# Start-up memsets of the running softmax state counted on the max_done, acc_done and total_done chain semaphores

A Trainium2 kernel in raw Bass, reviewed for correctness before it was run.

## The reference

~~~python
import numpy as np
import jax
import jax.numpy as jnp
def _softmax(x, axis=-1):
    return jax.nn.softmax(x, axis=axis)
def _gelu(x):
    return jax.nn.gelu(x, approximate=True)
def _silu(x):
    return jax.nn.silu(x)
def _sigmoid(x):
    return jax.nn.sigmoid(x)
def _layernorm(x, axis=-1, eps=1e-05):
    m = jnp.mean(x, axis=axis, keepdims=True)
    v = jnp.var(x, axis=axis, keepdims=True)
    return (x - m) / jnp.sqrt(v + eps)
def _scatter_add(tgt, idx, src, axis=0):
    return tgt.at[idx].add(src)
def _segment_sum(src, seg, n):
    return jax.ops.segment_sum(src, seg, n)
kernel_name = 'mk_perceiver_d1_seqx_r4_d71b80'
def setup_inputs(seed: int=0):
    np.random.seed(seed)
    _w = jnp.asarray
    def _rec_inputs():
        import jax
        import jax.numpy as jnp
        _rk = jax.random.key(seed)
        x = 7.22e-05 + 1 * jax.random.normal(jax.random.fold_in(_rk, 1), (1, 128, 256), jnp.float32)
        _lenS = 128 - jax.random.randint(jax.random.fold_in(_rk, 7), (1,), 0, max(1, 128 // 4) + 1, jnp.int32)
        _lenS2 = 12544 - jax.random.randint(jax.random.fold_in(_rk, 8), (1,), 0, max(1, 12544 // 4) + 1, jnp.int32)
        _ctx_1024P = jax.random.normal(jax.random.fold_in(_rk, 11), (1, 16, 256), jnp.float32)
        _ctx_1024c = jax.random.dirichlet(jax.random.fold_in(_rk, 511), 0.3 * jnp.ones((16,), jnp.float32), (1, 12544))
        _ctx_1024t = jnp.einsum('bsk,bkd->bsd', _ctx_1024c, _ctx_1024P)
        _ctx_1024t = _ctx_1024t * jax.lax.rsqrt(jnp.mean(jnp.square(_ctx_1024t)) + 1e-12) * 0.953939
        ctx_1024 = -0.000514642 + 1.00011 * (_ctx_1024t + 0.3 * jax.random.normal(jax.random.fold_in(_rk, 611), (1, 12544, 256), jnp.float32))
        return (x, ctx_1024)
    x, ctx_1024 = _rec_inputs()
    def _L0_xattn_setup():
        import jax, jax.numpy as jnp
        import numpy as np
        B, L_ENC, L_DEC, D = (16, 128, 128, 256)
        key = jax.random.key(seed)
        k1, k2, k3, k4, k5, k6 = jax.random.split(key, 6)
        encoder_hc = jax.random.normal(k1, (B, L_ENC, D), dtype=jnp.float32)
        decoder_hq = jax.random.normal(k2, (B, L_DEC, D), dtype=jnp.float32)
        w_sim = jax.random.normal(k3, (3 * D,), dtype=jnp.float32) * 0.02
        b_sim = jax.random.normal(k4, (1,), dtype=jnp.float32) * 0.02
        W_qv = jax.random.normal(k5, (4 * D, D), dtype=jnp.float32) * 0.02
        b_qv = jax.random.normal(k6, (D,), dtype=jnp.float32) * 0.02
        return {'encoder_hc': encoder_hc, 'decoder_hq': decoder_hq, 'w_sim': w_sim, 'b_sim': b_sim, 'W_qv': W_qv, 'b_qv': b_qv}
    _L0_xattn_all = _L0_xattn_setup()
    _L0_xattn_in = {k: v for k, v in _L0_xattn_all.items() if k in ('w_sim', 'b_sim', 'W_qv', 'b_qv')}
    del _L0_xattn_all
    def _L0_attn_setup():
        import math
        import jax, jax.numpy as jnp
        import numpy as np
        N_HEAD = 16
        def _rope_cos_sin(l, head_dim):
            scale = jnp.arange(0, head_dim, 2, dtype=jnp.float32)[:head_dim // 2]
            freqs = 1.0 / 10000.0 ** scale
            angles = jnp.arange(l, dtype=jnp.float32)[:, None] * freqs[None, :]
            return (jnp.cos(angles), jnp.sin(angles))
        def _rope_apply(x, cos, sin):
            b, l, h, hd = x.shape
            xp = x.astype(jnp.float32).reshape(b, l, h, hd // 2, 2)
            xr, xi = (xp[..., 0], xp[..., 1])
            c = cos[None, :, None, :]
            s = sin[None, :, None, :]
            out_r = xr * c - xi * s
            out_i = xr * s + xi * c
            out = jnp.stack([out_r, out_i], axis=-1).reshape(b, l, h, hd)
            return out.astype(x.dtype)
        key = jax.random.key(seed)
        ks = jax.random.split(key, 9)
        b, l, d = (2, 512, 256)
        sc = 1.0 / math.sqrt(d)
        inp = {'x': jax.random.normal(ks[0], (b, l, d), dtype=jnp.float32), 'Wq': jax.random.normal(ks[1], (d, d), dtype=jnp.float32) * sc, 'bq': jnp.zeros((d,), dtype=jnp.float32), 'Wk': jax.random.normal(ks[2], (d, d), dtype=jnp.float32) * sc, 'bk': jnp.zeros((d,), dtype=jnp.float32), 'Wv': jax.random.normal(ks[3], (d, d), dtype=jnp.float32) * sc, 'bv': jnp.zeros((d,), dtype=jnp.float32), 'Wo': jax.random.normal(ks[4], (d, d), dtype=jnp.float32) * sc, 'bo': jnp.zeros((d,), dtype=jnp.float32)}
        return inp
    _L0_attn_all = _L0_attn_setup()
    _L0_attn_in = {k: v for k, v in _L0_attn_all.items() if k in ('Wq', 'bq', 'Wk', 'bk', 'Wv', 'bv', 'Wo', 'bo')}
    del _L0_attn_all
    def _L0_ffn_setup():
        import jax, jax.numpy as jnp
        import numpy as np
        DIM = 256
        def _reference_tuple_inner(x, W_r, W_k, W_v, mu_r, mu_k):
            B, T, C = x.shape
            x_prev = jnp.concatenate([jnp.zeros((B, 1, C), x.dtype), x[:, :-1, :]], axis=1)
            xr = mu_r * x + (1.0 - mu_r) * x_prev
            xk = mu_k * x + (1.0 - mu_k) * x_prev
            r = jax.nn.sigmoid(jnp.einsum('btc,dc->btd', xr, W_r))
            k = jnp.einsum('btc,dc->btd', xk, W_k)
            k_act = jnp.square(jax.nn.relu(k))
            out = r * jnp.einsum('btc,dc->btd', k_act, W_v)
            new_state = x[:, -1, :]
            return (out, new_state)
        key = jax.random.key(seed)
        ks = jax.random.split(key, 6)
        B, T, C = (8, 512, DIM)
        x = jax.random.normal(ks[0], (B, T, C), dtype=jnp.float32)
        s = 1.0 / np.sqrt(C)
        W_r = jax.random.uniform(ks[1], (C, C), jnp.float32, -s, s)
        W_k = jax.random.uniform(ks[2], (C, C), jnp.float32, -s, s)
        W_v = jax.random.uniform(ks[3], (C, C), jnp.float32, -s, s)
        mu_r = jax.random.uniform(ks[4], (C,), jnp.float32)
        mu_k = jax.random.uniform(ks[5], (C,), jnp.float32)
        return {'x': x, 'W_r': W_r, 'W_k': W_k, 'W_v': W_v, 'mu_r': mu_r, 'mu_k': mu_k}
    _L0_ffn_all = _L0_ffn_setup()
    _L0_ffn_in = {k: v for k, v in _L0_ffn_all.items() if k in ('W_r', 'W_k', 'W_v', 'mu_r', 'mu_k')}
    del _L0_ffn_all
    return {'x': x, 'ctx_1024': ctx_1024, 'L0_xattn_w_sim': _L0_xattn_in['w_sim'], 'L0_xattn_b_sim': _L0_xattn_in['b_sim'], 'L0_xattn_W_qv': _L0_xattn_in['W_qv'], 'L0_xattn_b_qv': _L0_xattn_in['b_qv'], 'L0_attn_Wq': _L0_attn_in['Wq'], 'L0_attn_bq': _L0_attn_in['bq'], 'L0_attn_Wk': _L0_attn_in['Wk'], 'L0_attn_bk': _L0_attn_in['bk'], 'L0_attn_Wv': _L0_attn_in['Wv'], 'L0_attn_bv': _L0_attn_in['bv'], 'L0_attn_Wo': _L0_attn_in['Wo'], 'L0_attn_bo': _L0_attn_in['bo'], 'L0_ffn_W_r': _L0_ffn_in['W_r'], 'L0_ffn_W_k': _L0_ffn_in['W_k'], 'L0_ffn_W_v': _L0_ffn_in['W_v'], 'L0_ffn_mu_r': _L0_ffn_in['mu_r'], 'L0_ffn_mu_k': _L0_ffn_in['mu_k']}
def reference(x, ctx_1024, L0_xattn_w_sim, L0_xattn_b_sim, L0_xattn_W_qv, L0_xattn_b_qv, L0_attn_Wq, L0_attn_bq, L0_attn_Wk, L0_attn_bk, L0_attn_Wv, L0_attn_bv, L0_attn_Wo, L0_attn_bo, L0_ffn_W_r, L0_ffn_W_k, L0_ffn_W_v, L0_ffn_mu_r, L0_ffn_mu_k):
    import jax
    import jax.numpy as jnp
    def _L0_xattn_ref(encoder_hc, decoder_hq, w_sim, b_sim, W_qv, b_qv):
        import jax, jax.numpy as jnp
        import numpy as np
        B, L_ENC, L_DEC, D = (16, 128, 128, 256)
        d = encoder_hc.shape[-1]
        w1, w2, w3 = (w_sim[:d], w_sim[d:2 * d], w_sim[2 * d:])
        Sim = (encoder_hc @ w1)[:, :, None] + (decoder_hq @ w2)[:, None, :] + jnp.einsum('bid,bjd->bij', encoder_hc * w3, decoder_hq) + b_sim[0]
        A = jax.nn.softmax(Sim, axis=2)
        hq_hat = jnp.einsum('bij,bjd->bid', A, decoder_hq)
        Batt = jax.nn.softmax(jnp.max(Sim, axis=2), axis=1)
        hc_bar = jnp.einsum('bi,bid->bd', Batt, encoder_hc)[:, None, :]
        hc_hat = jnp.broadcast_to(hc_bar, encoder_hc.shape)
        feats = jnp.concatenate([encoder_hc, hq_hat, encoder_hc * hq_hat, encoder_hc * hc_hat], axis=-1)
        hcq = feats @ W_qv + b_qv
        return hcq
    def _L0_attn_ref(x, Wq, bq, Wk, bk, Wv, bv, Wo, bo):
        import math
        import jax, jax.numpy as jnp
        import numpy as np
        N_HEAD = 16
        def _rope_cos_sin(l, head_dim):
            scale = jnp.arange(0, head_dim, 2, dtype=jnp.float32)[:head_dim // 2]
            freqs = 1.0 / 10000.0 ** scale
            angles = jnp.arange(l, dtype=jnp.float32)[:, None] * freqs[None, :]
            return (jnp.cos(angles), jnp.sin(angles))
        def _rope_apply(x, cos, sin):
            b, l, h, hd = x.shape
            xp = x.astype(jnp.float32).reshape(b, l, h, hd // 2, 2)
            xr, xi = (xp[..., 0], xp[..., 1])
            c = cos[None, :, None, :]
            s = sin[None, :, None, :]
            out_r = xr * c - xi * s
            out_i = xr * s + xi * c
            out = jnp.stack([out_r, out_i], axis=-1).reshape(b, l, h, hd)
            return out.astype(x.dtype)
        b, l, d = x.shape
        h = N_HEAD
        hd = d // h
        q = (x @ Wq + bq).reshape(b, l, h, hd)
        k = (x @ Wk + bk).reshape(b, l, h, hd)
        v = (x @ Wv + bv).reshape(b, l, h, hd)
        cos, sin = _rope_cos_sin(l, hd)
        q = _rope_apply(q, cos, sin)
        k = _rope_apply(k, cos, sin)
        score = jnp.einsum('blhd,bmhd->bhlm', q, k) / math.sqrt(hd)
        ctx = jnp.einsum('bhlm,bmhd->blhd', score, v).reshape(b, l, d)
        return ctx @ Wo + bo
    def _L0_ffn_ref(x, W_r, W_k, W_v, mu_r, mu_k):
        import jax, jax.numpy as jnp
        import numpy as np
        DIM = 256
        def _reference_tuple_inner(x, W_r, W_k, W_v, mu_r, mu_k):
            B, T, C = x.shape
            x_prev = jnp.concatenate([jnp.zeros((B, 1, C), x.dtype), x[:, :-1, :]], axis=1)
            xr = mu_r * x + (1.0 - mu_r) * x_prev
            xk = mu_k * x + (1.0 - mu_k) * x_prev
            r = jax.nn.sigmoid(jnp.einsum('btc,dc->btd', xr, W_r))
            k = jnp.einsum('btc,dc->btd', xk, W_k)
            k_act = jnp.square(jax.nn.relu(k))
            out = r * jnp.einsum('btc,dc->btd', k_act, W_v)
            new_state = x[:, -1, :]
            return (out, new_state)
        return _reference_tuple_inner(x, W_r, W_k, W_v, mu_r, mu_k)[0]
    x = x + _L0_xattn_ref(_layernorm(x, axis=-1), ctx_1024, L0_xattn_w_sim, L0_xattn_b_sim, L0_xattn_W_qv, L0_xattn_b_qv)
    x = x + _L0_attn_ref(_layernorm(x, axis=-1), L0_attn_Wq, L0_attn_bq, L0_attn_Wk, L0_attn_bk, L0_attn_Wv, L0_attn_bv, L0_attn_Wo, L0_attn_bo)
    x = x + _L0_ffn_ref(_layernorm(x, axis=-1), L0_ffn_W_r, L0_ffn_W_k, L0_ffn_W_v, L0_ffn_mu_r, L0_ffn_mu_k)
    return x
_drawn_inputs = setup_inputs
def setup_inputs(seed=0):
    import zlib
    import numpy as np
    out = dict(_drawn_inputs(seed))
    spreads = {'L0_attn_bq': (0.0, 0.1),
     'L0_attn_bk': (0.0, 0.1),
     'L0_attn_bv': (0.0, 0.1),
     'L0_attn_bo': (0.0, 2.0)}
    factors = {'L0_ffn_W_r': 8.0,
     'L0_ffn_W_k': 8.0,
     'L0_ffn_W_v': 8.0,
     'L0_ffn_mu_r': 8.0,
     'L0_ffn_mu_k': 8.0}
    for name, (base, spread) in spreads.items():
        noise = np.random.default_rng([zlib.crc32(name.encode()), seed]).standard_normal(out[name].shape)
        drawn = base * np.exp(spread * noise) if base else spread * noise
        out[name] = jnp.asarray(drawn.astype(out[name].dtype))
    for name, factor in factors.items():
        out[name] = (out[name] * factor).astype(out[name].dtype)
    return out
~~~

## The kernel before

This version passed the check below.

~~~python
from contextlib import ExitStack
import numpy as np
import concourse.bass as bass
from concourse import mybir
P = 128
F32 = mybir.dt.float32
F32R = mybir.dt.float32r
BF16 = mybir.dt.bfloat16
ALU = mybir.AluOpType
ACT = mybir.ActivationFunctionType
AX_X = mybir.AxisListType.X
L = 128
D = 256
DH = D // P
HEADS = 16
HEAD_D = D // HEADS
S = 12544
TILES = 4
CHUNK = TILES * P
RING = 4
FULL = S // CHUNK
LAST_TILES = (S - FULL * CHUNK) // P
CHUNKS = FULL + 1
LOOPED = (FULL - RING) // RING * RING
EPS = 1e-5
GATE_FLOOR = -87.0
FAR_BELOW = 3.0e38
WB_QV = 0
WB_QK = 4 * DH
WB_V = WB_QK + 2 * DH
WB_O = WB_V + DH
WB_FK = WB_O + DH
WB_FR = WB_FK + DH
WB_FV = WB_FR + DH
WB = WB_FV + DH
VC_W1, VC_W2, VC_W3, VC_MUR, VC_MUK = (DH * n for n in range(5))
BR_QV, BR_O, BR_Q, BR_V, BR_SIM = 0, D, 2 * D, 4 * D, 5 * D
BR = 5 * D + 1
C_ID, C_MASK, C_ONES, C_COS = 0, P, 2 * P, 3 * P
C_SIN = C_COS + 2 * D
C_ALL = C_SIN + 2 * D
def build(nc, x, ctx_in, weights_in, vec_in, bias_in, const_in, out):
    ctx_full = ctx_in[0:FULL * CHUNK, :].rearrange("(k p t) d -> k p (t d)", p=P, t=TILES)
    ctx_last = ctx_in[FULL * CHUNK:S, :].rearrange("(p t) d -> p (t d)", t=LAST_TILES)
    with ExitStack() as stack:
        def sb(name, shape, dt=F32):
            return stack.enter_context(nc.sbuf_tensor(name, shape, dt))
        def ps(name, shape, dt=F32):
            return stack.enter_context(nc.psum_tensor(name, shape, dt))
        def sem(name):
            return stack.enter_context(nc.semaphore(name))
        const = sb("const", [P, C_ALL])
        ident = const[:, C_ID:C_ID + P]
        block_mask = const[:, C_MASK:C_MASK + P]
        ones = const[:, C_ONES:C_ONES + P]
        rope_cos = const[:, C_COS:C_COS + 2 * D]
        rope_sin = const[:, C_SIN:C_SIN + 2 * D]
        w = sb("w", [P, WB, D])
        vec = sb("vec", [P, 5 * DH])
        bias = sb("bias", [1, BR])
        x_sb = sb("x_sb", [P, D])
        ctx_rows = sb("ctx_rows", [P, RING, TILES, D])
        ctx_high = sb("ctx_high", [P, 2, DH, CHUNK], F32R)
        ctx_low = sb("ctx_low", [P, 2, DH, CHUNK], F32R)
        probs = sb("probs", [P, 2, CHUNK])
        probs_turned = sb("probs_turned", [P, 2, TILES, P])
        unused = sb("unused", [P, CHUNK], BF16)
        neg_max = sb("neg_max", [P, RING])
        rescale = sb("rescale", [P, RING])
        row_sum = sb("row_sum", [P, RING])
        acc = sb("acc", [P, D])
        total = sb("total", [P, 1])
        ln_six = sb("ln_six", [P, 3, 6])
        ln_mv = sb("ln_mv", [P, 3, 2])
        ln_var = sb("ln_var", [P, 3])
        ln_rstd = sb("ln_rstd", [P, 3])
        minus_half = sb("minus_half", [P, 1])
        normed = sb("normed", [P, 3, D])
        normed_t = sb("normed_t", [P, 2, DH, P])
        q_t = sb("q_t", [P, DH, P])
        q_high = sb("q_high", [P, DH, P], F32R)
        q_low = sb("q_low", [P, DH, P], F32R)
        warm = sb("warm", [P, 1])
        sim_max = sb("sim_max", [P, 1])
        batt_neg_max = sb("batt_neg_max", [P, 1])
        batt = sb("batt", [P, 1])
        batt_inv = sb("batt_inv", [P, 1])
        hc_hat_t = sb("hc_hat_t", [P, DH, P])
        total_inv = sb("total_inv", [P, 1])
        hq = sb("hq", [P, D])
        hq_t = sb("hq_t", [P, DH, P])
        h_hq_t = sb("h_hq_t", [P, DH, P])
        x1 = sb("x1", [P, D])
        qk_cos = sb("qk_cos", [P, 2 * D])
        qk_sin = sb("qk_sin", [P, 2 * D])
        qk = sb("qk", [P, 2 * D])
        v = sb("v", [P, D])
        q_rot_t = sb("q_rot_t", [P, DH, P])
        kv = sb("kv", [P, DH, P])
        heads_t = sb("heads_t", [P, DH, P])
        x2 = sb("x2", [P, D])
        shifted = sb("shifted", [P, DH, P + 1])
        step_t = sb("step_t", [P, DH, P])
        xk_t = sb("xk_t", [P, DH, P])
        xr_t = sb("xr_t", [P, DH, P])
        k_relu = sb("k_relu", [P, DH, P])
        k_act = sb("k_act", [P, DH, P])
        gate_in = sb("gate_in", [P, D])
        gate_exp = sb("gate_exp", [P, D])
        gate_den = sb("gate_den", [P, D])
        gate = sb("gate", [P, D])
        mixed_out = sb("mixed_out", [P, D])
        x3 = sb("x3", [P, D])
        ctx_turned_ps = ps("ctx_turned_ps", [P, DH, CHUNK])
        scores_ps = ps("scores_ps", [P, 2, CHUNK])
        probs_turned_ps = ps("probs_turned_ps", [P, 2, CHUNK])
        mixed_ps = ps("mixed_ps", [P, CHUNK])
        side_ps = ps("side_ps", [P, CHUNK])
        hcq_ps = side_ps[:, 0:D]
        x_loaded = sem("x_loaded")
        const_loaded = sem("const_loaded")
        vec_loaded = sem("vec_loaded")
        bias_loaded = sem("bias_loaded")
        w_loaded = sem("w_loaded")
        ctx_loaded = [sem(f"ctx_loaded{r}") for r in range(RING)]
        out_stored = sem("out_stored")
        minus_half_set = sem("minus_half_set")
        shift_zeroed = sem("shift_zeroed")
        start_set = sem("start_set")
        stats_done = sem("stats_done")
        mv_done = sem("mv_done")
        var_done = sem("var_done")
        rstd_done = sem("rstd_done")
        normed_done = sem("normed_done")
        normed_turned = sem("normed_turned")
        normed_t_done = sem("normed_t_done")
        q_done = sem("q_done")
        q_high_done = sem("q_high_done")
        q_low_done = sem("q_low_done")
        ctx_turned = sem("ctx_turned")
        high_done = sem("high_done")
        low_done = sem("low_done")
        scores_done = sem("scores_done")
        max_done = sem("max_done")
        exp_done = sem("exp_done")
        rescale_done = sem("rescale_done")
        probs_turned_done = sem("probs_turned_done")
        probs_copied = sem("probs_copied")
        mixed_done = sem("mixed_done")
        acc_done = sem("acc_done")
        total_done = sem("total_done")
        hw1_done = sem("hw1_done")
        sim_max_done = sem("sim_max_done")
        sim_max_spread = sem("sim_max_spread")
        batt_max_done = sem("batt_max_done")
        batt_done = sem("batt_done")
        hc_bar_done = sem("hc_bar_done")
        batt_inv_done = sem("batt_inv_done")
        hc_hat_done = sem("hc_hat_done")
        total_inv_done = sem("total_inv_done")
        hq_done = sem("hq_done")
        hq_turned = sem("hq_turned")
        hq_t_done = sem("hq_t_done")
        h_hq_done = sem("h_hq_done")
        hcq_done = sem("hcq_done")
        x1_done = sem("x1_done")
        qk_projected = sem("qk_projected")
        v_projected = sem("v_projected")
        cos_done = sem("cos_done")
        sin_done = sem("sin_done")
        qk_done = sem("qk_done")
        v_done = sem("v_done")
        q_rot_turned = sem("q_rot_turned")
        q_rot_t_done = sem("q_rot_t_done")
        kv_done = sem("kv_done")
        kv_masked = sem("kv_masked")
        heads_done = sem("heads_done")
        heads_copied = sem("heads_copied")
        attn_done = sem("attn_done")
        x2_done = sem("x2_done")
        step_done = sem("step_done")
        xk_done = sem("xk_done")
        xr_done = sem("xr_done")
        k_projected = sem("k_projected")
        r_projected = sem("r_projected")
        k_relu_done = sem("k_relu_done")
        k_act_done = sem("k_act_done")
        gate_in_done = sem("gate_in_done")
        gate_exp_done = sem("gate_exp_done")
        gate_den_done = sem("gate_den_done")
        gate_done = sem("gate_done")
        mix_done = sem("mix_done")
        mixed_out_done = sem("mixed_out_done")
        x3_done = sem("x3_done")
        block = stack.enter_context(nc.Block())
        def tiles_of(k):
            return LAST_TILES if isinstance(k, int) and k == CHUNKS - 1 else TILES
        @block.sync
        def _(sp):
            sp.dma_start(x_sb[:, :], x).then_inc(x_loaded, 16)
            for k in range(RING):
                sp.dma_start(ctx_rows[:, k, :, :], ctx_full[k].rearrange("p (t d) -> p t d", t=TILES))\
                    .then_inc(ctx_loaded[k], 16)
            sp.dma_start(w[:, :, :], weights_in.rearrange("p (b n) -> p b n", b=WB)).then_inc(w_loaded, 16)
            with sp.Fori(0, (FULL - RING) // RING) as turn_of_ring:
                base = turn_of_ring * RING
                for u in range(RING):
                    sp.wait_ge(mixed_done, base + (u + 1))
                    src = ctx_full[bass.ds(base + (u + RING), 1), :, :]
                    sp.dma_start(ctx_rows[:, u, :, :], src.rearrange("k p (t d) -> p (k t) d", t=TILES))\
                        .then_inc(ctx_loaded[u], 16)
            k = CHUNKS - 1
            sp.wait_ge(mixed_done, k - RING + 1)
            sp.dma_start(ctx_rows[:, k % RING, 0:LAST_TILES, :],
                         ctx_last.rearrange("p (t d) -> p t d", t=LAST_TILES)).then_inc(ctx_loaded[k % RING], 16)
            sp.wait_ge(x3_done, 1)
            sp.dma_start(out, x3[:, :]).then_inc(out_stored, 16)
            sp.wait_ge(out_stored, 16)
        @block.gpsimd
        def _(pool):
            nc.gpsimd.memset(minus_half[:, :], -0.5).then_inc(minus_half_set, 1)
            nc.gpsimd.memset(shifted[:, :, 0:1], 0.0).then_inc(shift_zeroed, 1)
            pool.wait_ge(minus_half_set, 1)
            for n in range(3):
                pool.wait_ge(var_done, n + 1)
                nc.gpsimd.tensor_tensor(out=ln_rstd[:, n:n + 1], in0=ln_var[:, n:n + 1], in1=minus_half[:, :],
                                        op=ALU.pow).then_inc(rstd_done, 1)
        @block.scalar
        def _(act):
            act.dma_start(const[:, :], const_in).then_inc(const_loaded, 16)
            act.dma_start(vec[:, :], vec_in).then_inc(vec_loaded, 16)
            act.dma_start(bias[:, :], bias_in).then_inc(bias_loaded, 16)
            act.wait_ge(minus_half_set, 1)
            nc.scalar.activation(warm[:, :], minus_half[:, :], ACT.Exp)
            def take_high(k, u):
                width = tiles_of(k) * P
                act.wait_ge(ctx_turned, k + 1)
                for a in range(DH):
                    nc.scalar.activation(ctx_high[:, u % 2, a, 0:width], ctx_turned_ps[:, a, 0:width],
                                         ACT.Copy).then_inc(high_done, 1)
            def exps(k, u):
                width = tiles_of(k) * P
                act.wait_ge(max_done, k + 1)
                nc.scalar.activation(probs[:, u % 2, 0:width], scores_ps[:, u % 2, 0:width], ACT.Exp,
                                     bias=neg_max[:, u:u + 1], accum_out=row_sum[:, u:u + 1])\
                    .then_inc(exp_done, 1)
                before = (u - 1) % RING
                nc.scalar.activation(rescale[:, u:u + 1], neg_max[:, before:before + 1], ACT.Exp,
                                     bias=neg_max[:, u:u + 1], scale=-1.0).then_inc(rescale_done, 1)
            take_high(0, 0)
            act.wait_ge(q_done, 1)
            nc.scalar.activation(q_high[:, :, :], q_t[:, :, :], ACT.Copy).then_inc(q_high_done, 1)
            take_high(1, 1)
            exps(0, 0)
            with act.Fori(0, LOOPED // RING) as turn_of_ring:
                base = turn_of_ring * RING
                for u in range(RING):
                    take_high(base + (u + 2), (u + 2) % RING)
                    exps(base + (u + 1), (u + 1) % RING)
            for k in range(LOOPED, CHUNKS):
                if k + 2 < CHUNKS:
                    take_high(k + 2, (k + 2) % RING)
                if k + 1 < CHUNKS:
                    exps(k + 1, (k + 1) % RING)
            act.wait_ge(batt_max_done, 1)
            nc.scalar.activation(batt[:, :], sim_max[:, :], ACT.Exp, bias=batt_neg_max[:, :]).then_inc(batt_done, 1)
            act.wait_ge(hq_turned, 1)
            nc.scalar.activation(hq_t[:, :, :], probs_turned_ps[:, 0, 0:D].rearrange("p (a l) -> p a l", a=DH),
                                 ACT.Copy).then_inc(hq_t_done, 1)
            act.wait_ge(normed_turned, 2)
            nc.scalar.activation(normed_t[:, 1, :, :], probs_turned_ps[:, 0, 0:D].rearrange("p (a l) -> p a l", a=DH),
                                 ACT.Copy).then_inc(normed_t_done, 1)
            act.wait_ge(v_projected, 1)
            nc.scalar.activation(v[:, :], mixed_ps[:, 0:D], ACT.Copy).then_inc(v_done, 1)
            act.wait_ge(q_rot_turned, 1)
            nc.scalar.activation(q_rot_t[:, :, :], probs_turned_ps[:, 0, 0:D].rearrange("p (a l) -> p a l", a=DH),
                                 ACT.Copy).then_inc(q_rot_t_done, 1)
            act.wait_ge(heads_done, 1)
            nc.scalar.activation(heads_t[:, :, :], mixed_ps[:, 0:D].rearrange("p (a l) -> p a l", a=DH),
                                 ACT.Copy).then_inc(heads_copied, 1)
            act.wait_ge(shift_zeroed, 1)
            act.wait_ge(normed_turned, 3)
            nc.scalar.activation(shifted[:, :, 1:P + 1], probs_turned_ps[:, 0, 0:D].rearrange("p (a l) -> p a l", a=DH),
                                 ACT.Copy).then_inc(normed_t_done, 1)
            act.wait_ge(k_relu_done, 1)
            nc.scalar.activation(k_act[:, :, :], k_relu[:, :, :], ACT.Square).then_inc(k_act_done, 1)
            act.wait_ge(gate_in_done, 1)
            nc.scalar.activation(gate_exp[:, :], gate_in[:, :], ACT.Exp, scale=-1.0).then_inc(gate_exp_done, 1)
        @block.vector
        def _(dve):
            def layer_norm(n, source):
                nc.vector.bn_stats(ln_six[:, n, :], source).then_inc(stats_done, 1)
                dve.wait_ge(stats_done, n + 1)
                nc.vector.bn_aggr(ln_mv[:, n, :], ln_six[:, n, :]).then_inc(mv_done, 1)
                dve.wait_ge(mv_done, n + 1)
                nc.vector.tensor_scalar_add(ln_var[:, n:n + 1], ln_mv[:, n, 1:2], EPS).then_inc(var_done, 1)
                dve.wait_ge(rstd_done, n + 1)
                nc.vector.tensor_scalar(normed[:, n, :], source, ln_mv[:, n, 0:1], ln_rstd[:, n:n + 1],
                                        ALU.subtract, ALU.mult).then_inc(normed_done, 1)
            def take_low(k, u):
                width = tiles_of(k) * P
                for a in range(DH):
                    dve.wait_ge(high_done, k * DH + (a + 1))
                    nc.vector.tensor_tensor(out=ctx_low[:, u % 2, a, 0:width], in0=ctx_turned_ps[:, a, 0:width],
                                            in1=ctx_high[:, u % 2, a, 0:width].bitcast(F32), op=ALU.subtract)\
                        .then_inc(low_done, 1)
            def running_max(k, u):
                width = tiles_of(k) * P
                before = (u - 1) % RING
                dve.wait_ge(scores_done, k + 1)
                dve.wait_ge(max_done, k + 0)
                nc.vector.tensor_scalar(unused[:, 0:width], scores_ps[:, u % 2, 0:width], -1.0,
                                        neg_max[:, before:before + 1], ALU.mult, ALU.min,
                                        accum_out=neg_max[:, u:u + 1]).then_inc(max_done, 1)
            def copy_probs(k, u):
                for half in range(tiles_of(k) // 2):
                    dve.wait_ge(probs_turned_done, 2 * k + (half + 1))
                    nc.vector.tensor_copy(probs_turned[:, u % 2, 2 * half:2 * half + 2, :],
                                          probs_turned_ps[:, half, 0:2 * P].rearrange("p (t l) -> p t l", t=2))\
                        .then_inc(probs_copied, 1)
            def accumulate(k, u):
                dve.wait_ge(rescale_done, k + 1)
                dve.wait_ge(exp_done, k + 1)
                dve.wait_ge(total_done, k + 0)
                nc.vector.scalar_tensor_tensor(total[:, :], total[:, :], rescale[:, u:u + 1], row_sum[:, u:u + 1],
                                               ALU.mult, ALU.add).then_inc(total_done, 1)
                dve.wait_ge(mixed_done, k + 1)
                dve.wait_ge(acc_done, k + 0)
                nc.vector.scalar_tensor_tensor(acc[:, :], acc[:, :], rescale[:, u:u + 1], mixed_ps[:, 0:D],
                                               ALU.mult, ALU.add).then_inc(acc_done, 1)
            nc.vector.memset(neg_max[:, RING - 1:RING], FAR_BELOW).then_inc(start_set, 1)
            nc.vector.memset(acc[:, :], 0.0).then_inc(start_set, 1)
            nc.vector.memset(total[:, :], 0.0).then_inc(start_set, 1)
            dve.wait_ge(x_loaded, 16)
            layer_norm(0, x_sb[:, :])
            dve.wait_ge(normed_turned, 1)
            nc.vector.tensor_copy(normed_t[:, 0, :, :], side_ps[:, 0:D].rearrange("p (a l) -> p a l", a=DH))\
                .then_inc(normed_t_done, 1)
            dve.wait_ge(vec_loaded, 16)
            dve.wait_ge(normed_t_done, 1)
            for a in range(DH):
                last = nc.vector.tensor_scalar(q_t[:, a, :], normed_t[:, 0, a, :], vec[:, VC_W3 + a:VC_W3 + a + 1],
                                               vec[:, VC_W2 + a:VC_W2 + a + 1], ALU.mult, ALU.add)
            last.then_inc(q_done, 1)
            dve.wait_ge(q_high_done, 1)
            nc.vector.tensor_tensor(out=q_low[:, :, :], in0=q_t[:, :, :], in1=q_high[:, :, :].bitcast(F32),
                                    op=ALU.subtract).then_inc(q_low_done, 1)
            dve.wait_ge(start_set, 3)
            take_low(0, 0)
            take_low(1, 1)
            running_max(0, 0)
            with dve.Fori(0, LOOPED // RING) as turn_of_ring:
                base = turn_of_ring * RING
                for u in range(RING):
                    copy_probs(base + u, u)
                    running_max(base + (u + 1), (u + 1) % RING)
                    take_low(base + (u + 2), (u + 2) % RING)
                    accumulate(base + u, u)
            for k in range(LOOPED, CHUNKS):
                copy_probs(k, k % RING)
                if k + 1 < CHUNKS:
                    running_max(k + 1, (k + 1) % RING)
                if k + 2 < CHUNKS:
                    take_low(k + 2, (k + 2) % RING)
                if k == CHUNKS - 2:
                    u = (CHUNKS - 1) % RING
                    dve.wait_ge(hw1_done, 1)
                    dve.wait_ge(max_done, CHUNKS)
                    nc.vector.tensor_tensor(out=sim_max[:, :], in0=side_ps[:, D:D + 1], in1=neg_max[:, u:u + 1],
                                            op=ALU.subtract).then_inc(sim_max_done, 1)
                if k == CHUNKS - 1:
                    dve.wait_ge(sim_max_spread, 1)
                    nc.vector.tensor_reduce(batt_neg_max[:, :], scores_ps[:, 1, 0:P], axis=AX_X, op=ALU.max,
                                            negate=True).then_inc(batt_max_done, 1)
                accumulate(k, k % RING)
            dve.wait_ge(total_done, CHUNKS)
            nc.vector.reciprocal(total_inv[:, :], total[:, :]).then_inc(total_inv_done, 1)
            dve.wait_ge(total_inv_done, 1)
            dve.wait_ge(acc_done, CHUNKS)
            nc.vector.tensor_scalar(hq[:, :], acc[:, :], total_inv[:, :], None, ALU.mult).then_inc(hq_done, 1)
            dve.wait_ge(hc_bar_done, 1)
            nc.vector.reciprocal(batt_inv[:, :], scores_ps[:, 0, DH:DH + 1]).then_inc(batt_inv_done, 1)
            dve.wait_ge(batt_inv_done, 1)
            for a in range(DH):
                last = nc.vector.tensor_scalar(hc_hat_t[:, a, :], normed_t[:, 0, a, :], scores_ps[:, 0, a:a + 1],
                                               batt_inv[:, :], ALU.mult, ALU.mult)
            last.then_inc(hc_hat_done, 1)
            dve.wait_ge(hq_t_done, 1)
            nc.vector.tensor_tensor(out=h_hq_t[:, :, :], in0=normed_t[:, 0, :, :], in1=hq_t[:, :, :],
                                    op=ALU.mult).then_inc(h_hq_done, 1)
            dve.wait_ge(hcq_done, 1)
            nc.vector.tensor_tensor(out=x1[:, :], in0=hcq_ps, in1=x_sb[:, :], op=ALU.add).then_inc(x1_done, 1)
            dve.wait_ge(x1_done, 1)
            layer_norm(1, x1[:, :])
            dve.wait_ge(qk_projected, 1)
            nc.vector.tensor_tensor(out=qk_cos[:, :], in0=scores_ps[:, 0, :], in1=rope_cos, op=ALU.mult)\
                .then_inc(cos_done, 1)
            for part in range(2):
                last = nc.vector.tensor_tensor(out=qk_sin[:, part:2 * D:2], in0=scores_ps[:, 0, 1 - part:2 * D:2],
                                               in1=rope_sin[:, part:2 * D:2], op=ALU.mult)
            last.then_inc(sin_done, 1)
            dve.wait_ge(cos_done, 1)
            dve.wait_ge(sin_done, 1)
            nc.vector.tensor_tensor(out=qk[:, :], in0=qk_cos[:, :], in1=qk_sin[:, :], op=ALU.add).then_inc(qk_done, 1)
            dve.wait_ge(kv_done, 1)
            nc.vector.tensor_tensor(out=kv[:, :, :], in0=ctx_turned_ps[:, :, 0:P],
                                    in1=block_mask.unsqueeze(1).to_broadcast([P, DH, P]), op=ALU.mult)\
                .then_inc(kv_masked, 1)
            dve.wait_ge(attn_done, 1)
            nc.vector.tensor_tensor(out=x2[:, :], in0=side_ps[:, D:2 * D], in1=x1[:, :], op=ALU.add).then_inc(x2_done, 1)
            dve.wait_ge(x2_done, 1)
            layer_norm(2, x2[:, :])
            dve.wait_ge(normed_t_done, 3)
            nc.vector.tensor_tensor(out=step_t[:, :, :], in0=shifted[:, :, 1:P + 1], in1=shifted[:, :, 0:P],
                                    op=ALU.subtract).then_inc(step_done, 1)
            dve.wait_ge(step_done, 1)
            for mixed_t, col, done in ((xk_t, VC_MUK, xk_done), (xr_t, VC_MUR, xr_done)):
                for a in range(DH):
                    last = nc.vector.scalar_tensor_tensor(mixed_t[:, a, :], step_t[:, a, :], vec[:, col + a:col + a + 1],
                                                          shifted[:, a, 0:P], ALU.mult, ALU.add)
                last.then_inc(done, 1)
            dve.wait_ge(k_projected, 1)
            nc.vector.tensor_scalar(k_relu[:, :, :], ctx_turned_ps[:, :, 0:P], 0.0, None, ALU.max)\
                .then_inc(k_relu_done, 1)
            dve.wait_ge(r_projected, 1)
            nc.vector.tensor_scalar(gate_in[:, :], side_ps[:, 0:D], GATE_FLOOR, None, ALU.max).then_inc(gate_in_done, 1)
            dve.wait_ge(gate_exp_done, 1)
            nc.vector.tensor_scalar_add(gate_den[:, :], gate_exp[:, :], 1.0).then_inc(gate_den_done, 1)
            dve.wait_ge(gate_den_done, 1)
            nc.vector.reciprocal(gate[:, :], gate_den[:, :]).then_inc(gate_done, 1)
            dve.wait_ge(gate_done, 1)
            dve.wait_ge(mix_done, 1)
            nc.vector.tensor_tensor(out=mixed_out[:, :], in0=mixed_ps[:, 0:D], in1=gate[:, :], op=ALU.mult)\
                .then_inc(mixed_out_done, 1)
            dve.wait_ge(mixed_out_done, 1)
            nc.vector.tensor_tensor(out=x3[:, :], in0=mixed_out[:, :], in1=x2[:, :], op=ALU.add).then_inc(x3_done, 1)
        @block.tensor
        def _(pe):
            def turn(k, u):
                for t in range(tiles_of(k)):
                    for a in range(DH):
                        last = nc.tensor.transpose(ctx_turned_ps[:, a, t * P:(t + 1) * P],
                                                   ctx_rows[:, u, t, a * P:(a + 1) * P], ident)
                last.then_inc(ctx_turned, 1)
            def score(k, u):
                width = tiles_of(k) * P
                out_ps = scores_ps[:, u % 2, 0:width]
                pe.wait_ge(high_done, k * DH + DH)
                first = True
                for a in range(DH):
                    for q_part in (q_high, q_low):
                        nc.tensor.matmul(out_ps, q_part[:, a, :], ctx_high[:, u % 2, a, 0:width],
                                         start=first, stop=False)
                        first = False
                pe.wait_ge(low_done, k * DH + DH)
                for a in range(DH):
                    last = nc.tensor.matmul(out_ps, q_high[:, a, :], ctx_low[:, u % 2, a, 0:width],
                                            start=False, stop=(a == DH - 1))
                last.then_inc(scores_done, 1)
            def turn_probs(k, u):
                pe.wait_ge(exp_done, k + 1)
                for half in range(tiles_of(k) // 2):
                    for t in range(2):
                        col = (2 * half + t) * P
                        last = nc.tensor.transpose(probs_turned_ps[:, half, t * P:(t + 1) * P],
                                                   probs[:, u % 2, col:col + P], ident)
                    last.then_inc(probs_turned_done, 1)
            def mix(k, u):
                if not (isinstance(k, int) and k == 0):
                    pe.wait_ge(acc_done, k + 0)
                tiles = tiles_of(k)
                for t in range(tiles):
                    if t % 2 == 0:
                        pe.wait_ge(probs_copied, 2 * k + (t // 2 + 1))
                    last = nc.tensor.matmul(mixed_ps[:, 0:D], probs_turned[:, u % 2, t, :], ctx_rows[:, u, t, :],
                                            start=(t == 0), stop=(t == tiles - 1))
                last.then_inc(mixed_done, 1)
            def features(kind, source, start=False, stop=False):
                for a in range(DH):
                    last = nc.tensor.matmul(hcq_ps, source[:, a, :], w[:, WB_QV + kind * DH + a, :],
                                            start=start and a == 0, stop=stop and a == DH - 1, skip_group_check=True)
                return last
            pe.wait_ge(const_loaded, 16)
            pe.wait_ge(ctx_loaded[0], 16)
            turn(0, 0)
            pe.wait_ge(normed_done, 1)
            for a in range(DH):
                last = nc.tensor.transpose(side_ps[:, a * P:(a + 1) * P], normed[:, 0, a * P:(a + 1) * P], ident)
            last.then_inc(normed_turned, 1)
            pe.wait_ge(low_done, DH)
            pe.wait_ge(ctx_loaded[1], 16)
            turn(1, 1)
            pe.wait_ge(q_high_done, 1)
            pe.wait_ge(q_low_done, 1)
            score(0, 0)
            with pe.Fori(0, LOOPED // RING) as turn_of_ring:
                base = turn_of_ring * RING
                for u in range(RING):
                    score(base + (u + 1), (u + 1) % RING)
                    turn_probs(base + u, u)
                    if u + 2 < RING:
                        pe.wait_ge(ctx_loaded[u + 2], turn_of_ring * 16 + 16)
                    else:
                        pe.wait_ge(ctx_loaded[u + 2 - RING], turn_of_ring * 16 + 32)
                    turn(base + (u + 2), (u + 2) % RING)
                    mix(base + u, u)
            for k in range(LOOPED, CHUNKS):
                if k + 1 < CHUNKS:
                    score(k + 1, (k + 1) % RING)
                turn_probs(k, k % RING)
                if k + 2 < CHUNKS:
                    pe.wait_ge(ctx_loaded[(k + 2) % RING], 16 * ((k + 2) // RING + 1))
                    turn(k + 2, (k + 2) % RING)
                if k == LOOPED:
                    pe.wait_ge(bias_loaded, 16)
                    pe.wait_ge(w_loaded, 16)
                    nc.tensor.matmul(hcq_ps, ones[0:1, :], bias[0:1, BR_QV:BR_QV + D], start=True, stop=False,
                                     skip_group_check=True)
                    for a in range(DH):
                        nc.tensor.matmul(side_ps[:, D:D + 1], normed_t[:, 0, a, :], vec[:, VC_W1 + a:VC_W1 + a + 1],
                                         start=False, stop=False, skip_group_check=True)
                    nc.tensor.matmul(side_ps[:, D:D + 1], ones[0:1, :], bias[0:1, BR_SIM:BR_SIM + 1],
                                     start=False, stop=True, skip_group_check=True).then_inc(hw1_done, 1)
                    features(0, normed_t[:, 0, :, :])
                mix(k, k % RING)
                if k == CHUNKS - 2:
                    pe.wait_ge(sim_max_done, 1)
                    nc.tensor.matmul(scores_ps[:, 1, 0:P], sim_max[:, 0:1].to_broadcast([P, P]), ident,
                                     start=True, stop=True).then_inc(sim_max_spread, 1)
            pe.wait_ge(batt_done, 1)
            for a in range(DH):
                nc.tensor.matmul(scores_ps[:, 0, a:a + 1], normed[:, 0, a * P:(a + 1) * P], batt[:, :],
                                 start=True, stop=True)
            nc.tensor.matmul(scores_ps[:, 0, DH:DH + 1], ones, batt[:, :], start=True, stop=True)\
                .then_inc(hc_bar_done, 1)
            pe.wait_ge(hq_done, 1)
            for a in range(DH):
                last = nc.tensor.transpose(probs_turned_ps[:, 0, a * P:(a + 1) * P], hq[:, a * P:(a + 1) * P], ident)
            last.then_inc(hq_turned, 1)
            pe.wait_ge(hc_hat_done, 1)
            features(3, hc_hat_t)
            pe.wait_ge(hq_t_done, 1)
            features(1, hq_t)
            pe.wait_ge(h_hq_done, 1)
            features(2, h_hq_t, stop=True).then_inc(hcq_done, 1)
            nc.tensor.matmul(scores_ps[:, 0, :], ones[0:1, :], bias[0:1, BR_Q:BR_Q + 2 * D], start=True, stop=False)
            nc.tensor.matmul(mixed_ps[:, 0:D], ones[0:1, :], bias[0:1, BR_V:BR_V + D], start=True, stop=False)
            pe.wait_ge(normed_done, 2)
            for a in range(DH):
                last = nc.tensor.transpose(probs_turned_ps[:, 0, a * P:(a + 1) * P], normed[:, 1, a * P:(a + 1) * P], ident)
            last.then_inc(normed_turned, 1)
            pe.wait_ge(normed_t_done, 2)
            for a in range(DH):
                last = nc.tensor.matmul(scores_ps[:, 0, :], normed_t[:, 1, a, :],
                                        w[:, WB_QK + 2 * a:WB_QK + 2 * a + 2, :], start=False, stop=(a == DH - 1))
            last.then_inc(qk_projected, 1)
            for a in range(DH):
                last = nc.tensor.matmul(mixed_ps[:, 0:D], normed_t[:, 1, a, :], w[:, WB_V + a, :],
                                        start=False, stop=(a == DH - 1))
            last.then_inc(v_projected, 1)
            nc.tensor.matmul(side_ps[:, D:2 * D], ones[0:1, :], bias[0:1, BR_O:BR_O + D], start=True, stop=False)
            pe.wait_ge(qk_done, 1)
            for a in range(DH):
                last = nc.tensor.transpose(probs_turned_ps[:, 0, a * P:(a + 1) * P], qk[:, a * P:(a + 1) * P], ident)
            last.then_inc(q_rot_turned, 1)
            pe.wait_ge(v_done, 1)
            for a in range(DH):
                last = nc.tensor.matmul(ctx_turned_ps[:, a, 0:P], qk[:, D + a * P:D + (a + 1) * P],
                                        v[:, a * P:(a + 1) * P], start=True, stop=True)
            last.then_inc(kv_done, 1)
            pe.wait_ge(q_rot_t_done, 1)
            pe.wait_ge(kv_masked, 1)
            for a in range(DH):
                last = nc.tensor.matmul(mixed_ps[:, a * P:(a + 1) * P], kv[:, a, :], q_rot_t[:, a, :],
                                        start=True, stop=True)
            last.then_inc(heads_done, 1)
            pe.wait_ge(heads_copied, 1)
            for a in range(DH):
                last = nc.tensor.matmul(side_ps[:, D:2 * D], heads_t[:, a, :], w[:, WB_O + a, :],
                                        start=False, stop=(a == DH - 1))
            last.then_inc(attn_done, 1)
            pe.wait_ge(normed_done, 3)
            for a in range(DH):
                last = nc.tensor.transpose(probs_turned_ps[:, 0, a * P:(a + 1) * P], normed[:, 2, a * P:(a + 1) * P], ident)
            last.then_inc(normed_turned, 1)
            pe.wait_ge(xk_done, 1)
            for b in range(DH):
                for a in range(DH):
                    last = nc.tensor.matmul(ctx_turned_ps[:, b, 0:P], w[:, WB_FK + a, b * P:(b + 1) * P], xk_t[:, a, :],
                                            start=(a == 0), stop=(a == DH - 1))
            last.then_inc(k_projected, 1)
            pe.wait_ge(xr_done, 1)
            for a in range(DH):
                last = nc.tensor.matmul(side_ps[:, 0:D], xr_t[:, a, :], w[:, WB_FR + a, :],
                                        start=(a == 0), stop=(a == DH - 1))
            last.then_inc(r_projected, 1)
            pe.wait_ge(k_act_done, 1)
            for a in range(DH):
                last = nc.tensor.matmul(mixed_ps[:, 0:D], k_act[:, a, :], w[:, WB_FV + a, :],
                                        start=(a == 0), stop=(a == DH - 1))
            last.then_inc(mix_done, 1)
def constants():
    c = np.zeros((P, C_ALL), np.float32)
    c[:, C_ID:C_ID + P] = np.eye(P, dtype=np.float32)
    head = np.arange(P) // HEAD_D
    c[:, C_MASK:C_MASK + P] = (head[:, None] == head[None, :]) * np.float32(HEAD_D ** -0.5)
    c[:, C_ONES:C_ONES + P] = 1.0
    power = np.arange(0, HEAD_D, 2).astype(np.float64)
    freqs = np.where(power < 10, 10000.0 ** -power, 0.0).astype(np.float32)
    angles = np.arange(L, dtype=np.float32)[:, None] * freqs[None, :]
    cos, sin = np.cos(angles), np.sin(angles)
    c[:, C_COS:C_COS + 2 * D] = np.tile(np.repeat(cos, 2, axis=1), (1, 2 * HEADS))
    c[:, C_SIN:C_SIN + 2 * D] = np.tile(np.stack([-sin, sin], axis=-1).reshape(L, HEAD_D), (1, 2 * HEADS))
    return c
def kernel(**inputs):
    import concourse.bacc as bacc
    from concourse.bass_utils import run_bass_kernel_spmd
    a = {name: np.asarray(value) for name, value in inputs.items()}
    def blocks(m):
        return [m[i:i + P] for i in range(0, m.shape[0], P)]
    wq, wk = blocks(a["L0_attn_Wq"]), blocks(a["L0_attn_Wk"])
    packed = blocks(a["L0_xattn_W_qv"]) + [wq[0], wk[0], wq[1], wk[1]] + blocks(a["L0_attn_Wv"]) \
        + blocks(a["L0_attn_Wo"]) + blocks(a["L0_ffn_W_k"].T) + blocks(a["L0_ffn_W_r"].T) + blocks(a["L0_ffn_W_v"].T)
    columns = [a["L0_xattn_w_sim"].reshape(3 * DH, P), a["L0_ffn_mu_r"].reshape(DH, P), a["L0_ffn_mu_k"].reshape(DH, P)]
    rows = [a["L0_xattn_b_qv"], a["L0_attn_bo"], a["L0_attn_bq"], a["L0_attn_bk"], a["L0_attn_bv"], a["L0_xattn_b_sim"]]
    arrays = {
        "x": a["x"].reshape(L, D),
        "ctx": a["ctx_1024"].reshape(S, D),
        "weights": np.concatenate(packed, axis=1),
        "vec": np.concatenate(columns, axis=0).T,
        "bias": np.concatenate(rows).reshape(1, BR),
        "const": constants(),
    }
    arrays = {name + "_dram": np.ascontiguousarray(value) for name, value in arrays.items()}
    nc = bacc.Bacc("TRN2", target_bir_lowering=False, num_devices=1)
    args = [nc.dram_tensor(name, value.shape, F32, kind="ExternalInput").ap() for name, value in arrays.items()]
    out = nc.dram_tensor("out_dram", (L, D), F32, kind="ExternalOutput").ap()
    build(nc, *args, out)
    result = run_bass_kernel_spmd(nc, [arrays], core_ids=[0])
    return result.results[0]["out_dram"].reshape(1, L, D)
~~~

## The change

The streaming cross-attention keeps three running values, `neg_max`, `acc` and `total`, each seeded by a Vector memset and then updated once per context chunk. The change drops the separate `start_set` semaphore and lets each memset be the first increment of its own chain: `max_done`, `acc_done` or `total_done`. Every wait on those three semaphores moves up by one, so chunk 0 waits for its seed exactly as chunk k waits for chunk k-1. The special case for chunk 0 in `mix` goes away.

~~~diff
--- before.py
+++ after.py
@@ -125,9 +125,8 @@
         ctx_loaded = [sem(f"ctx_loaded{r}") for r in range(RING)]
         out_stored = sem("out_stored")
         minus_half_set = sem("minus_half_set")
         shift_zeroed = sem("shift_zeroed")
-        start_set = sem("start_set")
         stats_done = sem("stats_done")
         mv_done = sem("mv_done")
         var_done = sem("var_done")
         rstd_done = sem("rstd_done")
@@ -239,9 +238,9 @@
                     nc.scalar.activation(ctx_high[:, u % 2, a, 0:width], ctx_turned_ps[:, a, 0:width],
                                          ACT.Copy).then_inc(high_done, 1)
             def exps(k, u):
                 width = tiles_of(k) * P
-                act.wait_ge(max_done, k + 1)
+                act.wait_ge(max_done, k + 2)
                 nc.scalar.activation(probs[:, u % 2, 0:width], scores_ps[:, u % 2, 0:width], ACT.Exp,
                                      bias=neg_max[:, u:u + 1], accum_out=row_sum[:, u:u + 1])\
                     .then_inc(exp_done, 1)
                 before = (u - 1) % RING
@@ -307,9 +306,9 @@
             def running_max(k, u):
                 width = tiles_of(k) * P
                 before = (u - 1) % RING
                 dve.wait_ge(scores_done, k + 1)
-                dve.wait_ge(max_done, k + 0)
+                dve.wait_ge(max_done, k + 1)
                 nc.vector.tensor_scalar(unused[:, 0:width], scores_ps[:, u % 2, 0:width], -1.0,
                                         neg_max[:, before:before + 1], ALU.mult, ALU.min,
                                         accum_out=neg_max[:, u:u + 1]).then_inc(max_done, 1)
             def copy_probs(k, u):
@@ -320,18 +319,18 @@
                         .then_inc(probs_copied, 1)
             def accumulate(k, u):
                 dve.wait_ge(rescale_done, k + 1)
                 dve.wait_ge(exp_done, k + 1)
-                dve.wait_ge(total_done, k + 0)
+                dve.wait_ge(total_done, k + 1)
                 nc.vector.scalar_tensor_tensor(total[:, :], total[:, :], rescale[:, u:u + 1], row_sum[:, u:u + 1],
                                                ALU.mult, ALU.add).then_inc(total_done, 1)
                 dve.wait_ge(mixed_done, k + 1)
-                dve.wait_ge(acc_done, k + 0)
+                dve.wait_ge(acc_done, k + 1)
                 nc.vector.scalar_tensor_tensor(acc[:, :], acc[:, :], rescale[:, u:u + 1], mixed_ps[:, 0:D],
                                                ALU.mult, ALU.add).then_inc(acc_done, 1)
-            nc.vector.memset(neg_max[:, RING - 1:RING], FAR_BELOW).then_inc(start_set, 1)
-            nc.vector.memset(acc[:, :], 0.0).then_inc(start_set, 1)
-            nc.vector.memset(total[:, :], 0.0).then_inc(start_set, 1)
+            nc.vector.memset(neg_max[:, RING - 1:RING], FAR_BELOW).then_inc(max_done, 1)
+            nc.vector.memset(acc[:, :], 0.0).then_inc(acc_done, 1)
+            nc.vector.memset(total[:, :], 0.0).then_inc(total_done, 1)
             dve.wait_ge(x_loaded, 16)
             layer_norm(0, x_sb[:, :])
             dve.wait_ge(normed_turned, 1)
             nc.vector.tensor_copy(normed_t[:, 0, :, :], side_ps[:, 0:D].rearrange("p (a l) -> p a l", a=DH))\
@@ -344,9 +343,8 @@
             last.then_inc(q_done, 1)
             dve.wait_ge(q_high_done, 1)
             nc.vector.tensor_tensor(out=q_low[:, :, :], in0=q_t[:, :, :], in1=q_high[:, :, :].bitcast(F32),
                                     op=ALU.subtract).then_inc(q_low_done, 1)
-            dve.wait_ge(start_set, 3)
             take_low(0, 0)
             take_low(1, 1)
             running_max(0, 0)
             with dve.Fori(0, LOOPED // RING) as turn_of_ring:
@@ -364,20 +362,20 @@
                     take_low(k + 2, (k + 2) % RING)
                 if k == CHUNKS - 2:
                     u = (CHUNKS - 1) % RING
                     dve.wait_ge(hw1_done, 1)
-                    dve.wait_ge(max_done, CHUNKS)
+                    dve.wait_ge(max_done, CHUNKS + 1)
                     nc.vector.tensor_tensor(out=sim_max[:, :], in0=side_ps[:, D:D + 1], in1=neg_max[:, u:u + 1],
                                             op=ALU.subtract).then_inc(sim_max_done, 1)
                 if k == CHUNKS - 1:
                     dve.wait_ge(sim_max_spread, 1)
                     nc.vector.tensor_reduce(batt_neg_max[:, :], scores_ps[:, 1, 0:P], axis=AX_X, op=ALU.max,
                                             negate=True).then_inc(batt_max_done, 1)
                 accumulate(k, k % RING)
-            dve.wait_ge(total_done, CHUNKS)
+            dve.wait_ge(total_done, CHUNKS + 1)
             nc.vector.reciprocal(total_inv[:, :], total[:, :]).then_inc(total_inv_done, 1)
             dve.wait_ge(total_inv_done, 1)
-            dve.wait_ge(acc_done, CHUNKS)
+            dve.wait_ge(acc_done, CHUNKS + 1)
             nc.vector.tensor_scalar(hq[:, :], acc[:, :], total_inv[:, :], None, ALU.mult).then_inc(hq_done, 1)
             dve.wait_ge(hc_bar_done, 1)
             nc.vector.reciprocal(batt_inv[:, :], scores_ps[:, 0, DH:DH + 1]).then_inc(batt_inv_done, 1)
             dve.wait_ge(batt_inv_done, 1)
@@ -465,10 +463,9 @@
                         last = nc.tensor.transpose(probs_turned_ps[:, half, t * P:(t + 1) * P],
                                                    probs[:, u % 2, col:col + P], ident)
                     last.then_inc(probs_turned_done, 1)
             def mix(k, u):
-                if not (isinstance(k, int) and k == 0):
-                    pe.wait_ge(acc_done, k + 0)
+                pe.wait_ge(acc_done, k + 1)
                 tiles = tiles_of(k)
                 for t in range(tiles):
                     if t % 2 == 0:
                         pe.wait_ge(probs_copied, 2 * k + (t // 2 + 1))
~~~

## The check

The check is the build for the chip, then a run in the instruction-level simulator with its race detector on. The run must end, and the outputs must be finite and agree with the reference within bounds. The ways it can end:

A. it passes
B. a data race: two accesses to the same memory (SBUF, PSUM or DRAM) that nothing orders, a PSUM bank conflict among them
C. a semaphore race: a wait that different increments can meet, or an increment or clear that is not ordered with a wait and can change what the wait sees
D. deadlock or hang: instructions wait on each other for ever, whether the build finds the cycle, the simulator stops, or the run times out
E. NaN or inf turns up in an output or on the way
F. wrong values: finite, but they differ from the reference by more than the check allows
G. a read of memory that was never written or still holds another tile's data, or an access out of bounds
H. the build refuses the kernel: no space, an operand or instruction that the hardware rules do not allow, or a check of the builder such as low-precision accumulation
I. the chip stops the program with an error

## The review, before the run

**Sizes.** S = 12544 and CHUNK = 512 give FULL = 24, LAST_TILES = 2, CHUNKS = 25 and LOOPED = 20. Each compute loop therefore makes five trips of four chunks, and chunks 20 to 24 are unrolled.

**max_done.** The increments are the `neg_max[:, RING - 1:RING]` memset (1) and `running_max(0..24)` (25), so the final value is 26.
- Before `running_max(k)` issues, the count is 1 + k. Its wait is `dve.wait_ge(max_done, k + 1)`, which needs the memset and all k earlier maxima. For k = 0 this orders the read of column 3 after the memset.
- The same wait keeps successive writes to `unused` apart.
- After `running_max(k)` the count is k + 2. `exps` waits for `k + 2`, so `neg_max[:, u]` is written before it is used as bias. The older column read by `rescale` is covered too, including column 3 for k = 0.
- A missed shift here would have let `exps(k)` start one maximum early. The line was shifted.
- The `sim_max` step runs at k = 23, after `running_max(24)` has been issued, and waits for `CHUNKS + 1` = 26. This is reachable and exact.

**total_done.** The memset gives 1 and the 25 accumulations bring it to 26. `accumulate(k)` waits for `k + 1`, which is the seed plus k updates. The reciprocal waits for `CHUNKS + 1` = 26. Only Vector touches `total`.

**acc_done.** The counts are the same and the final value is 26.
- `accumulate(k)` waits for `k + 1` on Vector, so the read-modify-write of `acc` is ordered after the seed or the previous update.
- The scaling into `hq` waits for 26.
- Across engines, `mix(k)` on TensorE waits for `pe.wait_ge(acc_done, k + 1)`, meaning accumulations 0 to k-1 have finished reading `mixed_ps`. Leaving this at `k + 0` would have let TensorE overwrite the bank while Vector still read it. It was shifted.

**Deadlock.** `mix(0)` now waits for `acc_done >= 1`. The `acc` memset is the second Vector instruction and has no wait ahead of it, so this cannot close a cycle. `mix(k)` needs `accumulate(k-1)`, which needs `mix(k-1)`, as before.

**The removed wait.** `start_set >= 3` covered three memsets. Each seeded buffer has its first consumer behind its own chain semaphore:
- `neg_max` column 3 is read by `running_max(0)` and by the first `rescale`.
- `total` and `acc` are read by `accumulate(0)`.

Nothing between the old wait and those points reads a seed. `take_low` orders itself through `high_done`.

**Semaphore races.** All increments of each of the three semaphores come from Vector. Each update waits for the full previous count before it issues, so increments cannot swap and no threshold can be met by a different one. The thresholds inside `Fori` are still a loop expression plus a constant, the form already used for `exp_done` and `mixed_done`.

**Leftovers.** No use of `start_set` remains. `sim_max_done` and `batt_max_done` are separate semaphores and are rightly not shifted.

**Reuse that depends on these chains.**
- `row_sum`, `rescale` and `neg_max` slots are reused after four chunks. The wait for `running_max(k)` still names the same instruction, so the earlier margin is unchanged.
- `scores_ps` reuse rests on `exp_done` and `sim_max_done`, with identical event order.

**Data, dtypes and numerics.** Operands, shapes, seeds and matmul flags are all untouched. `FAR_BELOW` still drives the first rescale to zero.

**Least trusted place.** This is the `mix` wait, the only cross-engine guard of `mixed_ps` against early overwrite. With k = 20 it asks for 21, the seed plus accumulations 0 to 19, which is correct.

Chances: A 96%, B 1%, C 1%, D 1%, E 0.2%, F 0.4%, G 0.2%, H 0.2%, I 0%.

Forecast: A

## The result

The version passed the check.

## Which parts matter

Each of these was run through the same check:

- the change without its part at lines 376 to 470 (from `dve.wait_ge(total_done, CHUNKS)`) of the kernel before: failed with a data race ("RaceCondition: Single-core race (core 0) / READ(total) without proper synchronization with prior op WRITE(total) which is DVE instruction #186, but this READ is only synchronized with DVE instructions through #184. / Prior Instruction I-457 : DVE TensorScalarPtr wait:S[total_done]>=25 out=[dt.float32@total_set:[[1, 128], [1, 1]]] in=[dt.float32@total_set:[[1, 128], [1, 1]], dt.float32@rescale_set:[[4, 128], [1, 1]], dt.float32@row_sum_set:[[4, 128], [1, 1]]] op0=AluOpType.mult reverse0=False op1=AluOpType.add reverse1=False apply_transpose=False is_tenso")

## Why

**The count at the end of the chain decides.** `total_done` gets 1 from the memset and 25 from the accumulations, so it ends at 26. `dve.wait_ge(total_done, CHUNKS + 1)` asks for 26, so the reciprocal reads `total` after the last update.

The run that left out lines 376 to 470 kept the seed increment but put back `dve.wait_ge(total_done, CHUNKS)`. The value 25 means the seed plus updates 0 to 23, so the last update was not covered. The check named that pair: a "READ(total)" against a write whose own wait is "S[total_done]>=25". `accumulate(k)` waits for `k + 1`, so that write is the one of k = 24.

**The instruction numbers agree.** Counting only data instructions on Vector:
- Start-up takes 16: three memsets, four of `layer_norm(0, ...)`, one copy, two for `q_t`, one for `q_low`, four for `take_low`, one for `running_max(0)`.
- Chunks 0 to 22 take seven each, which reaches 177. Chunk 23 takes six, which reaches 183, with its `acc` update last.
- In chunk 24, `copy_probs` is #184, the `tensor_reduce` #185 and the `total` update #186.

The message gives the write as #186 and the bound as "#184". The `total_done` wait alone would reach only #182. The bound fits another path: `dve.wait_ge(mixed_done, k + 1)` leads to `mix(24)`, which waited for `probs_copied` at 49, the increment of #184. One update was thus left open.

**`mixed_ps`.** `mix(k)` asks for `acc_done >= k + 1`, the seed plus accumulations 0 to k-1, so the previous reader of the bank is done. A second path exists. Before its first matmul `mix(k)` also waits for `probs_copied` at 2k + 1, and `copy_probs(k)` follows `accumulate(k - 1)` in Vector's code. The left-out run also put back the old `mix` wait, yet the reported race was on `total`, not on `mixed_ps`. The old `mix` threshold on its own was not run.

**`hq`.** `dve.wait_ge(acc_done, CHUNKS + 1)` covers the seed and 25 updates. The wait on `total_inv_done` just above names a reciprocal that comes after the last `acc` update in Vector's order. Whether the old `acc_done` count alone would fail was not run.

**`exps`.** `act.wait_ge(max_done, k + 2)` covers the seed and maxima 0 to k, so `neg_max[:, u:u + 1]` is written before the exponential uses it as bias. At `k + 1` the wait would be met one maximum early. Not run.

**The chain waits on Vector.** `running_max(k)` and both updates in `accumulate(k)` wait for `k + 1`: the seed plus k earlier steps. For k = 0 this is what took over from `start_set`. For `total`, a wait of `k + 0` would leave the previous update open, the same kind of gap as in the failing run. Not run.

**`sim_max`.** At k = 23, `running_max(24)` has been issued, and `dve.wait_ge(max_done, CHUNKS + 1)` asks for 26, the exact final count. At 25 it could read the column before chunk 24's maximum. Not run.

**No hang, no mixed increments.** `mix(0)` now waits for `acc_done >= 1`. The `acc` memset that supplies it is the second Vector instruction and has no wait before it. All increments of the three semaphores come from Vector, each behind the full previous count.

**Not settled.** The left-out run changed three waits together and shows only the `total` one to be needed.

## On a chip

No chip run is shown. The Trainium skill's page "VectorE: DVE Perf Modes" says that the drain after each Vector instruction does not make a same-engine read-after-write safe and that a semaphore does; this version puts an exact semaphore count on each such step of the three chains. Whether the second path to `mixed_ps` through `probs_copied` would hold on silicon without the `acc_done` wait is not shown.

## The review in hindsight

The forecast was right. The deciding step was to write down each final value, 26, and set every wait against it; "The reciprocal waits for `CHUNKS + 1` = 26" is the very count that the left-out run broke by one.

There is one real flaw. The review called the `mix` wait "the only cross-engine guard of `mixed_ps` against early overwrite" and said that leaving it at `k + 0` "would have let TensorE overwrite the bank while Vector still read it". It did not look at the next wait in `mix`, `pe.wait_ge(probs_copied, 2 * k + (t // 2 + 1))`. That is met by a Vector copy issued after `accumulate(k - 1)`, and it stands before the first matmul. The left-out run had the old `mix` wait too, and the race it reported was on `total`. The reciprocal's wait deserved less trust than the `mix` wait, since no other wait there covers the last update; the `exps` and `sim_max` waits are alike in this by reading, and were not run.

## What to carry to other kernels

When a seed write becomes the first increment of an existing chain, every absolute threshold on that semaphore moves by one, including the waits after the loop that ask for the final count. Write down the final value and check each wait against it: here one stale final wait gave a race on the last update. Before calling a wait the only guard, follow the other waits ahead of the same access, since another semaphore may already order it.
